# A change to a kernel

A Trainium2 kernel in Tile. Each change is traced through the code before it is run; then its result is given, and at the end why.

## The inputs

From the reference program:

~~~python
kernel_name = 'mk_recurrent_d1_jaxref_r2_9a3359'
_drawn_inputs = setup_inputs
def setup_inputs(seed: int=0):
    np.random.seed(seed)
    _w = jnp.asarray
    def _L0_attn_setup():
        import jax, jax.numpy as jnp
        import numpy as np
        D_MODEL = 512
        N_HEADS = 16
        D_K = D_MODEL // N_HEADS
        WINDOW = 256
        NEG_INF = -1e+30
        key = jax.random.key(seed)
        ks = jax.random.split(key, 9)
        d = D_MODEL
        scale = 0.02
        return {'x': jax.random.normal(ks[0], (1, 1024, d), dtype=jnp.float32), 'Wq': jax.random.normal(ks[1], (d, d), dtype=jnp.float32) * scale, 'bq': jax.random.normal(ks[2], (d,), dtype=jnp.float32) * scale, 'Wk': jax.random.normal(ks[3], (d, d), dtype=jnp.float32) * scale, 'bk': jax.random.normal(ks[4], (d,), dtype=jnp.float32) * scale, 'Wv': jax.random.normal(ks[5], (d, d), dtype=jnp.float32) * scale, 'bv': jax.random.normal(ks[6], (d,), dtype=jnp.float32) * scale, 'Wo': jax.random.normal(ks[7], (d, d), dtype=jnp.float32) * scale, 'bo': jax.random.normal(ks[8], (d,), dtype=jnp.float32) * scale}
    _L0_attn_in = _L0_attn_setup()
    def _L0_ffn_setup():
        import jax, jax.numpy as jnp
        import numpy as np
        MAX_VAL = 100.0
        key = jax.random.key(seed)
        k1, k2, k3 = jax.random.split(key, 3)
        B, S, D_IN, D_OUT = (4, 4096, 512, 512)
        x = jax.random.normal(k1, (B, S, D_IN), dtype=jnp.float32)
        weights = jax.random.normal(k2, (D_OUT, D_IN), dtype=jnp.float32)
        scale = jnp.ones((D_OUT,), dtype=jnp.float32)
        bias = jax.random.normal(k3, (D_OUT,), dtype=jnp.float32)
        return {'x': x, 'weights': weights, 'scale': scale, 'bias': bias}
    _L0_ffn_in = _L0_ffn_setup()
    _d = {'L0_attn_x': _L0_attn_in['x'], 'L0_attn_Wq': _L0_attn_in['Wq'], 'L0_attn_bq': _L0_attn_in['bq'], 'L0_attn_Wk': _L0_attn_in['Wk'], 'L0_attn_bk': _L0_attn_in['bk'], 'L0_attn_Wv': _L0_attn_in['Wv'], 'L0_attn_bv': _L0_attn_in['bv'], 'L0_attn_Wo': _L0_attn_in['Wo'], 'L0_attn_bo': _L0_attn_in['bo'], 'L0_ffn_weights': _L0_ffn_in['weights'], 'L0_ffn_scale': _L0_ffn_in['scale'], 'L0_ffn_bias': _L0_ffn_in['bias']}
    _x0 = _d['L0_attn_x']
    _d['L0_attn_x'] = jax.random.normal(jax.random.fold_in(jax.random.key(seed), 1), (8, 1024, 512), dtype=_x0.dtype)
    del _x0
    return _d
def setup_inputs(seed=0):
    import zlib
    import numpy as np
    out = dict(_drawn_inputs(seed))
    spreads = {'L0_ffn_scale': (1.0, 0.2)}
    factors = {'L0_attn_bq': 22.212, 'L0_attn_bk': 64.0, 'L0_ffn_bias': 3.253}
    for name, (base, spread) in spreads.items():
        noise = np.random.default_rng([zlib.crc32(name.encode()), seed]).standard_normal(out[name].shape)
        drawn = base * np.exp(spread * noise) if base else spread * noise
        out[name] = jnp.asarray(drawn.astype(out[name].dtype))
    for name, factor in factors.items():
        out[name] = (out[name] * factor).astype(out[name].dtype)
    return out
~~~

## The kernel

This version passes the check below.

~~~python
import math
from contextlib import ExitStack
import concourse.bass as bass
import concourse.tile as tile
from concourse import mybir
from concourse.masks import make_identity
from concourse._compat import with_exitstack
F32 = mybir.dt.float32
BF16 = mybir.dt.bfloat16
AF = mybir.ActivationFunctionType
ALU = mybir.AluOpType
AX = mybir.AxisListType
P = 128
B = 8
L = 1024
D = 512
H = 16
DK = D // H
WINDOW = 256
NT = L // P
NC = D // P
NH = P // DK
HALF = 512
EPS = 1e-5
MAX_VAL = 100.0
MASKED = -1e30
LOWEST = -3.0e38
SCALE = 1.0 / math.sqrt(DK)
NW = L // WINDOW
MT = P // NW
assert MT == 32 and DK == 32 and NW == 4
S_QUADS = [
    [(4, 0, 512)],
    [(5, 0, 512)],
    [(6, 0, 512)],
    [(7, 0, 512)],
    [(7, 512, 1024)],
    [(4, 512, 640), (6, 512, 896)],
    [(5, 512, 768), (1, 0, 256)],
    [(3, 0, 512)],
    [(0, 0, 128), (2, 0, 384)],
]
T_QUADS = [
    [(1, 0, 0)],
    [(1, 1, 0)],
    [(1, 2, 0)],
    [(1, 3, 0)],
    [(1, 4, 0)],
    [(1, 5, 128), (1, 7, 384)],
    [(1, 6, 256), (0, 2, 256)],
    [(0, 0, 0)],
    [(0, 1, 128), (0, 3, 384)],
]
NQ = len(T_QUADS)
assert NQ == len(S_QUADS)
FIRST = {1: 0, 0: 6}
LAST = {1: 6, 0: 8}
TOTAL = {1: 0, 0: 7}
@with_exitstack
def tile_gated_window_attention(
    ctx: ExitStack,
    tc: tile.TileContext,
    x: bass.AP,
    wq: bass.AP,
    bq: bass.AP,
    wk: bass.AP,
    bk: bass.AP,
    wv: bass.AP,
    bv: bass.AP,
    wo: bass.AP,
    bo: bass.AP,
    fw: bass.AP,
    fscale: bass.AP,
    fbias: bass.AP,
    out: bass.AP,
):
    nc = tc.nc
    PSUM = bass.MemoryType.PSUM
    def pool(name, bufs, **kw):
        return ctx.enter_context(tc.tile_pool(name=name, bufs=bufs, **kw))
    const = pool("const", 1)
    xpool = pool("xpool", 4)
    xres = pool("xres", 2)
    seq = pool("seq", 2)
    vpool = pool("vpool", 16)
    qk = pool("qk", 3)
    heads = pool("heads", 4)
    probs = pool("probs", 2)
    total = pool("total", 1)
    tmp = pool("tmp", 6)
    parts = pool("parts", 1)
    rows_p = pool("rows", 2)
    small = pool("small", 4)
    spill = pool("spill", 2, space=bass.MemoryType.DRAM)
    ps_q = pool("ps_q", 1, space=PSUM)
    ps_a = pool("ps_a", 2, space=PSUM)
    ps_t = pool("ps_t", 2, space=PSUM)
    def bank(name, dtype=F32, n=512):
        return ps_t.tile([P, n], dtype, tag="bank", name=name)
    def temp(name):
        return tmp.tile([P, D], F32, tag="tmp", name=name)
    def tokens(a, b, it):
        return a[b].rearrange("(w m) d -> m w d", w=NW)[it * MT : (it + 1) * MT]
    xt = {}
    def load_x(b, it):
        t = xpool.tile([P, D], F32, tag="x", name=f"x_{b}_{it}")
        nc.sync.dma_start(t, tokens(x, b, it))
        xt[b, it] = t
    for it in range(4):
        load_x(0, it)
    ident = const.tile([P, P], F32, name="ident")
    make_identity(nc, ident)
    identb = const.tile([P, P], BF16, name="identb")
    nc.vector.tensor_copy(identb, ident)
    neg_half = const.tile([P, 4], F32, name="neg_half")
    nc.gpsimd.memset(neg_half, -0.5)
    ones = const.tile([P, DK], F32, name="ones")
    nc.gpsimd.memset(ones, 1.0)
    neg1 = const.tile([P, P], BF16, name="neg1")
    nc.gpsimd.memset(neg1, -1.0)
    after = const.tile([P, P], BF16, name="after")
    place_of = const.tile([P, P], BF16, name="place_of")
    stage = const.tile([P, P], F32, name="stage")
    nc.gpsimd.memset(after, 0.0)
    nc.gpsimd.memset(stage, 0.0)
    for h in range(NH):
        nc.vector.tensor_copy(
            stage[h * MT : (h + 1) * MT, :].rearrange("r (m w) -> r m w", w=NW),
            ident[h * MT : (h + 1) * MT, h * MT : (h + 1) * MT].unsqueeze(2).to_broadcast([MT, MT, NW]),
        )
        rows = after[h * MT : (h + 1) * MT, :].rearrange("r (m w) -> r m w", w=NW)
        nc.gpsimd.affine_select(
            out=rows, in_=rows, compare_op=ALU.is_ge, fill=MASKED, base=0,
            pattern=[[-1, MT], [0, NW]], channel_multiplier=1,
        )
    nc.vector.tensor_copy(place_of, stage)
    bq_c = const.tile([P, NC], F32, name="bq_c")
    bk_c = const.tile([P, NC], F32, name="bk_c")
    bv_c = const.tile([P, NC], F32, name="bv_c")
    with nc.allow_non_contiguous_dma(reason="three 2 KiB bias vectors, once"):
        for t, src in ((bq_c, bq), (bk_c, bk), (bv_c, bv)):
            nc.scalar.dma_start(t, src.rearrange("(c p) -> p c", p=P))
    rows = {}
    for name, src in (("bo", bo), ("fscale", fscale), ("fbias", fbias)):
        t = const.tile([P, D], F32, name=f"{name}_r")
        nc.scalar.dma_start(t, src.partition_broadcast(P))
        rows[name] = t
    wT = {}
    copies = [0]
    def evacuate(dst, src):
        copies[0] += 1
        if copies[0] % 2:
            nc.vector.tensor_copy(dst, src)
        else:
            nc.scalar.copy(dst, src)
    staged = {}
    def fetch_weight(name, src, where, tag):
        st = where.tile([P, NC, D], F32, tag=tag, name=f"{name}_st")
        for half in range(2):
            nc.scalar.dma_start(
                st[:, half * 2 : half * 2 + 2, :],
                src[half * 2 * P : (half + 1) * 2 * P, :].rearrange("(o p) d -> p o d", p=P),
            )
        staged[name] = st
    def turn_weight(name):
        st = staged.pop(name)
        dst = const.tile([P, NC, D], BF16 if name == "fw" else F32, name=f"{name}T")
        for c in range(NC):
            ps = bank(f"{name}T_{c}")
            for o in range(NC):
                nc.tensor.transpose(
                    ps[:, o * P : (o + 1) * P], st[:, o, c * P : (c + 1) * P], ident
                )
            if name == "fw":
                sg = temp(f"sign_{c}")
                nc.vector.tensor_scalar(sg, ps, 0.0, 2.0, ALU.is_ge, ALU.mult)
                nc.vector.tensor_scalar(dst[:, c, :], sg, -1.0, None, ALU.add)
            elif name == "wo":
                nc.vector.tensor_scalar(dst[:, c, :], ps, 0.5, None, ALU.mult)
            else:
                evacuate(dst[:, c, :], ps)
        wT[name] = dst
    xnT = {}
    def norm_work(b, half):
        its = range(4 * half, 4 * half + 4)
        mv, rstd, xn = {}, {}, {}
        def stats(i, it):
            if i == 0:
                mv[0] = small.tile([P, 4, 2], F32, tag="mv", name=f"mv_{b}_{half}")
            st = small.tile([P, 6], F32, tag="st", name=f"st_{b}_{it}")
            nc.vector.bn_stats(st, xt[b, it])
            nc.vector.bn_aggr(mv[0][:, i, :], st)
        def scale():
            rstd[0] = small.tile([P, 4], F32, tag="rstd", name=f"rstd_{b}_{half}")
            nc.vector.tensor_scalar(rstd[0], mv[0][:, :, 1], EPS, None, ALU.add)
            nc.gpsimd.tensor_tensor(rstd[0], rstd[0], neg_half, ALU.pow)
        def normalise(i, it):
            xn[it] = temp(f"xn_{b}_{it}")
            nc.vector.tensor_scalar(
                xn[it], xt.pop((b, it)), mv[0][:, i, 0:1], rstd[0][:, i : i + 1],
                ALU.subtract, ALU.mult,
            )
        def turn(i, it):
            if (b, half) not in xnT:
                xnT[b, half] = seq.tile([P, NC, HALF], F32, tag="xnT", name=f"xnT_{b}_{half}")
            ps = bank(f"xnT_ps_{b}_{it}")
            x = xn.pop(it)
            for c in range(NC):
                nc.tensor.transpose(ps[:, c * P : (c + 1) * P], x[:, c * P : (c + 1) * P], ident)
            nc.scalar.copy(
                xnT[b, half][:, :, i * P : (i + 1) * P], ps.rearrange("p (c t) -> p c t", c=NC)
            )
        ahead = [(0, lambda i=i, it=it: stats(i, it)) for i, it in enumerate(its)]
        ahead.append((0, scale))
        then = [
            ((0, lambda i=i, it=it: normalise(i, it)), (0.5, lambda i=i, it=it: turn(i, it)))
            for i, it in enumerate(its)
        ]
        return ahead, then
    def xn_cols(b, it):
        return xnT[b, it // 4][:, :, (it % 4) * P : (it % 4 + 1) * P]
    vt, qt, kt, gd = {}, {}, {}, {}
    def product(name, pairs, cost, after):
        hold = []
        def chunk(i, n, pair):
            if i == 0:
                hold.append(bank(name))
            lhsT, rhs = pair()
            nc.tensor.matmul(hold[0], lhsT=lhsT, rhs=rhs, start=(i == 0), stop=(i == n - 1))
            if i == n - 1:
                after(hold[0])
        n = len(pairs)
        return [(cost, lambda i=i, pair=pair: chunk(i, n, pair)) for i, pair in enumerate(pairs)]
    def values_work(b, it):
        def after(ps):
            vt[b, it] = vpool.tile([P, D], F32, tag="v", name=f"v_{b}_{it}")
            nc.scalar.copy(vt[b, it], ps)
        return product(
            f"v_ps_{b}_{it}",
            [(lambda c=c: (xn_cols(b, it)[:, c, :], wT["wv"][:, c, :])) for c in range(NC)],
            0.86,
            after,
        )
    def heads_work(b, g, half, which):
        w, bias, into = {"q": ("wq", bq_c, qt), "k": ("wk", bk_c, kt)}[which]
        def after(ps):
            if (b, g) not in into:
                into[b, g] = qk.tile([P, L], F32, tag=which, name=f"{which}_{b}_{g}")
            nc.scalar.activation(
                into[b, g][:, half * HALF : (half + 1) * HALF], ps, AF.Identity,
                bias=bias[:, g : g + 1], scale=1.0,
            )
        return product(
            f"{which}_ps_{b}_{g}_{half}",
            [
                (lambda c=c: (wT[w][:, c, g * P : (g + 1) * P], xnT[b, half][:, c, :]))
                for c in range(NC)
            ],
            0.86,
            after,
        )
    def gate_work(b, it):
        part, y, t = {}, {}, {}
        def split(k):
            if k == 0:
                for i in range(3):
                    part[i] = parts.tile([P, NC, P], BF16, tag=f"x{i}", name=f"x{i}_{b}_{it}")
                part["rest"] = parts.tile([P, NC, P], F32, tag="rest", name=f"rest_{b}_{it}")
            src = xn_cols(b, it) if k == 0 else part["rest"]
            nc.vector.tensor_copy(part[k], src)
            nc.gpsimd.tensor_tensor(
                part["rest"] if k == 0 else part[2], src, part[k], ALU.subtract
            )
        def after(ps):
            y[0] = temp(f"y_{b}_{it}")
            nc.vector.tensor_tensor(y[0], ps, rows["fscale"], ALU.mult)
            nc.gpsimd.tensor_tensor(y[0], y[0], rows["fbias"], ALU.add)
        def squash():
            nc.vector.tensor_scalar(y[0], y[0], MAX_VAL, -MAX_VAL, ALU.min, ALU.max)
            t[0] = temp(f"t_{b}_{it}")
            nc.scalar.activation(t[0], y[0], AF.Tanh, scale=0.5)
        def finish():
            nc.vector.scalar_tensor_tensor(t[0], t[0], 1.0, y[0], ALU.add, ALU.mult)
            if b not in gd:
                gd[b] = spill.tile([NT, P, D], F32, tag="g", name=f"g_{b}")
            nc.sync.dma_start(gd[b][it], t[0])
        main = product(
            f"y_ps_{b}_{it}",
            [(lambda i=i, c=c: (part[i][:, c, :], wT["fw"][:, c, :])) for i in range(3) for c in range(NC)],
            0.22,
            after,
        )
        return [(0, lambda: split(0)), (0, lambda: split(1))], main, [(0, squash), (0, finish)]
    def gates_work(b, its):
        units = [gate_work(b, it) for it in its]
        work = []
        for i, (pre, main, post) in enumerate(units):
            if i == 0:
                work += [pre[0], (0.3, lambda: None), pre[1], (0.3, lambda: None)]
            behind = list(units[i - 1][2]) if i else []
            front = list(units[i + 1][0]) if i + 1 < len(units) else []
            for k, atom in enumerate(main):
                work.append(atom)
                if k == 3 and behind:
                    work.append(behind[0])
                if k == 9 and behind:
                    work.append(behind[1])
            work += front[:1] + [(0.3, lambda: None)] + front[1:] + [(0.3, lambda: None)]
        work += [(0.9, lambda: None), units[-1][2][0], (0.9, lambda: None), units[-1][2][1]]
        return work
    mt = const.tile([P, NT, P], BF16, name="mt")
    nc.gpsimd.memset(mt, 0.0)
    pm = const.tile([P, 2, NT, NH], F32, name="pm")
    nc.gpsimd.memset(pm, LOWEST)
    shift = {}
    def quad(name):
        return ps_q.tile([P, NH, 512], F32, tag="quad", name=name)
    def head_rows(h):
        return slice(h * DK, (h + 1) * DK)
    def maxima_quad(b, g, n):
        sc = quad(f"s_{b}_{g}_{n}")
        at = 0
        for i, lo, hi in S_QUADS[n]:
            own = lo <= i * P < hi
            w = hi - lo
            for h in range(NH):
                nc.tensor.matmul(
                    sc[:, h, at : at + w],
                    lhsT=qt[b, g][head_rows(h), i * P : (i + 1) * P],
                    rhs=kt[b, g][head_rows(h), lo:hi],
                    start=(at == 0),
                    stop=not own,
                    skip_group_check=True,
                )
            if own:
                for h in range(NH):
                    nc.tensor.matmul(
                        sc[:, h, at + w - P : at + w],
                        lhsT=place_of[head_rows(h), :],
                        rhs=after[head_rows(h), :],
                        start=False,
                        stop=True,
                        skip_group_check=True,
                    )
            at += w
        at = 0
        for i, lo, hi in S_QUADS[n]:
            w = hi - lo
            nc.vector.tensor_reduce(
                pm[:, 0 if lo == 0 else 1, i, :], sc[:, :, at : at + w], AX.X, ALU.max
            )
            at += w
    def shift_parts(half):
        its = slice(half * 4, half * 4 + 4)
        m = small.tile([P, 4, NH], F32, tag="m", name="m")
        nc.vector.tensor_tensor(m, pm[:, 0, its, :], pm[:, 1, its, :], ALU.max)
        piece = mt.rearrange("p i (h r) -> p i h r", h=NH)[:, its]
        nc.vector.tensor_copy(piece[:, :, :, 0], m)
        nc.vector.tensor_tensor(m, m, piece[:, :, :, 0], ALU.subtract)
        nc.vector.tensor_copy(piece[:, :, :, 1], m)
        nc.vector.tensor_tensor(piece[:, :, :, 2], m, piece[:, :, :, 1], ALU.subtract)
    def shift_rows(b, g, half):
        ps = bank(f"mT_ps_{b}_{g}_{half}", BF16)
        for i in range(4):
            nc.tensor.transpose(ps[:, i * P : (i + 1) * P], mt[:, half * 4 + i, :], identb)
        t = rows_p.tile([P, HALF], BF16, tag=f"shift{half}", name=f"shift_{b}_{g}_{half}")
        nc.scalar.copy(t, ps)
        shift[b, g, half] = t
    def segments(n):
        at, segs = 0, []
        for f, j, lo in T_QUADS[n]:
            segs.append((f, j, lo, HALF - lo, at))
            at += HALF - lo
        return segs, at
    pts = {}
    def probs_quad(b, g, n):
        segs, width = segments(n)
        sc = quad(f"t_{b}_{g}_{n}")
        for k, (f, j, lo, w, at) in enumerate(segs):
            q0 = f * HALF + lo
            for h in range(NH):
                nc.tensor.matmul(
                    sc[:, h, at : at + w],
                    lhsT=kt[b, g][head_rows(h), j * P : (j + 1) * P],
                    rhs=qt[b, g][head_rows(h), q0 : q0 + w],
                    start=(k == 0),
                    stop=False,
                    skip_group_check=True,
                )
        for f, j, lo, w, at in segs:
            if j * P >= f * HALF:
                for h in range(NH):
                    nc.tensor.matmul(
                        sc[:, h, at : at + P],
                        lhsT=after[head_rows(h), :],
                        rhs=place_of[head_rows(h), :],
                        start=False,
                        stop=False,
                        skip_group_check=True,
                    )
        for f, j, lo, w, at in segs:
            for h in range(NH):
                r = slice(h * DK, h * DK + 3)
                nc.tensor.matmul(
                    sc[:, h, at : at + w],
                    lhsT=neg1[r, :],
                    rhs=shift[b, g, f][r, lo : lo + w],
                    start=False,
                    stop=True,
                    skip_group_check=True,
                )
        into = [f for f in (0, 1) if TOTAL[f] == n]
        if into:
            pt = total.tile([P, NH, HALF], F32, tag=f"total{into[0]}", name=f"p_{b}_{g}_{n}")
        else:
            pt = probs.tile([P, NH, HALF], F32, tag="p", name=f"p_{b}_{g}_{n}")
        nc.scalar.activation(pt[:, :, :width], sc[:, :, :width], AF.Exp, scale=SCALE)
        pts[b, g, n] = pt
    av = {}
    aT = {}
    def attend_quad(b, g, n):
        segs, _ = segments(n)
        for k, (f, j, lo, w, at) in enumerate(segs):
            first = n == FIRST[f]
            if first:
                av[b, g, f] = ps_a.tile([P, HALF], F32, tag="av", name=f"av_{b}_{g}_{f}")
            for h in range(NH):
                nc.tensor.matmul(
                    av[b, g, f][head_rows(h), lo : lo + w],
                    lhsT=vt[b, j][:, g * P + h * DK : g * P + (h + 1) * DK],
                    rhs=pts[b, g, n][:, h, at : at + w],
                    start=first,
                    stop=(n == LAST[f] and all(s[0] != f for s in segs[k + 1 :])),
                    skip_group_check=True,
                )
    def add_probs(b, g, n):
        segs, _ = segments(n)
        for f, j, lo, w, at in segs:
            if n > TOTAL[f]:
                t = pts[b, g, TOTAL[f]][:, :, lo : lo + w]
                nc.gpsimd.tensor_tensor(t, t, pts[b, g, n][:, :, at : at + w], ALU.add)
        for f in (0, 1):
            if n == TOTAL[f]:
                for early in range(FIRST[f], n):
                    for f2, j, lo, w, at in segments(early)[0]:
                        if f2 == f:
                            t = pts[b, g, n][:, :, lo : lo + w]
                            nc.gpsimd.tensor_tensor(
                                t, t, pts[b, g, early][:, :, at : at + w], ALU.add
                            )
    inv = {}
    def sum_keys(b, g, f):
        ps = bank(f"sum_{b}_{g}_{f}")
        for h in range(NH):
            nc.tensor.matmul(
                ps[head_rows(h), :],
                lhsT=ones,
                rhs=pts[b, g, TOTAL[f]][:, h, :],
                start=True,
                stop=True,
                skip_group_check=True,
            )
        inv[b, g, f] = temp(f"r_{b}_{g}_{f}"), ps
    def invert(b, g, f, part):
        r, ps = inv[b, g, f]
        cols = slice(part * P, (part + 1) * P)
        nc.vector.reciprocal(r[:, cols], ps[:, cols])
    def normalise_heads(b, g, f):
        aT[b, g, f] = heads.tile([P, HALF], F32, tag=f"a{f}", name=f"aT_{b}_{g}_{f}")
        nc.vector.tensor_tensor(aT[b, g, f], av[b, g, f], inv[b, g, f][0], ALU.mult)
    back = {}
    def output_work(b, it):
        def fetch():
            g = xres.tile([P, D], F32, tag="gb", name=f"gb_{b}_{it}")
            nc.sync.dma_start(g, gd[b][it])
            xr = xres.tile([P, D], F32, tag="xb", name=f"xb_{b}_{it}")
            nc.sync.dma_start(xr, tokens(x, b, it))
            back[it] = g, xr
        def after(ps):
            gb, xr = back.pop(it)
            s = temp(f"s_{b}_{it}")
            nc.vector.tensor_tensor(s, ps, rows["bo"], ALU.add)
            nc.gpsimd.tensor_tensor(s, s, gb, ALU.mult)
            nc.gpsimd.tensor_tensor(s, s, xr, ALU.add)
            nc.sync.dma_start(tokens(out, b, it), s)
        main = product(
            f"o_ps_{b}_{it}",
            [
                (lambda g=g: (aT[b, g, it // 4][:, (it % 4) * P : (it % 4 + 1) * P], wT["wo"][:, g, :]))
                for g in range(NC)
            ],
            0.86,
            after,
        )
        return (0, fetch), main
    def outputs_work(b, its):
        units = [output_work(b, it) for it in its]
        work = [units[0][0]]
        for i, (_, main) in enumerate(units):
            if i + 1 < len(units):
                work.append(units[i + 1][0])
            work += main
        return work
    def loads(b, its):
        return [(0, lambda it=it: load_x(b, it)) for it in its]
    def mix(main, light):
        out, n = [], len(main)
        for i, atom in enumerate(main):
            lo, hi = i * len(light) // n, (i + 1) * len(light) // n
            out += light[lo:hi]
            out.append(atom)
        return out
    def flat(pairs):
        return [atom for pair in pairs for atom in pair]
    def qk_half(b, g, half):
        return heads_work(b, g, half, "q") + heads_work(b, g, half, "k")
    def beside(b, g):
        more = b + 1 < B
        if g == 0:
            work = qk_half(b, 2, 0) + qk_half(b, 2, 1)
            if b > 0:
                work = work[:8] + outputs_work(b - 1, (4, 5, 6, 7)) + work[8:]
                work += outputs_work(b - 1, (0, 1, 2, 3))
            else:
                work += gates_work(b, range(4))
            return work
        gates = list(range(4 if b == 0 else 0, NT))
        if not more:
            return {1: qk_half(b, 3, 0) + qk_half(b, 3, 1) + gates_work(b, gates[:2]),
                    2: gates_work(b, gates[2:5]), 3: gates_work(b, gates[5:])}[g]
        if g == 1:
            ahead, then = norm_work(b + 1, 0)
            first = [it for it in gates if it < 4]
            work = loads(b + 1, range(4)) + qk_half(b, 3, 0)
            work = mix(work + (gates_work(b, first) if first else []), ahead)
            rest = qk_half(b, 3, 1) + gates_work(b, [it for it in gates if it >= 4])
            return work + mix(rest, flat(then) + loads(b + 1, range(4, 8)))
        if g == 2:
            ahead, then = norm_work(b + 1, 1)
            v = [values_work(b + 1, it) for it in range(4)]
            work = v[0] + v[1] + qk_half(b + 1, 0, 0)
            return ahead + mix(work, flat(then)) + qk_half(b + 1, 0, 1) + v[2] + v[3]
        work = qk_half(b + 1, 1, 0) + qk_half(b + 1, 1, 1)
        for it in range(4, NT):
            work += values_work(b + 1, it)
        return work
    class Beside:
        def __init__(self, work):
            self.work = list(work)
            self.cost = sum(c for c, _ in self.work)
            self.spent = 0.0
        def fill(self, share):
            while self.work and self.spent + self.work[0][0] / 2 <= share * self.cost + 1e-9:
                c, fn = self.work.pop(0)
                self.spent += c
                fn()
        def finish(self):
            self.fill(2.0)
    ctx.enter_context(tc.manual_schedule())
    fetch_weight("wk", wk, probs, "p")
    fetch_weight("wq", wq, probs, "p")
    fetch_weight("wv", wv, total, "total1")
    fetch_weight("fw", fw, total, "total0")
    for half in range(2):
        ahead, then = norm_work(0, half)
        for _, fn in ahead + flat(then):
            fn()
        if half == 0:
            for it in range(4, NT):
                load_x(0, it)
            turn_weight("wk")
    turn_weight("wq")
    fetch_weight("wo", wo, probs, "p")
    for _, fn in heads_work(0, 0, 0, "k") + heads_work(0, 0, 1, "q"):
        fn()
    start = heads_work(0, 0, 1, "k") + heads_work(0, 0, 0, "q")
    start += [(1.8, lambda: turn_weight("wv"))]
    for it in range(NT):
        start += values_work(0, it)
        if it == 3:
            start += [(1.8, lambda: turn_weight("fw"))]
    start += qk_half(0, 1, 0) + qk_half(0, 1, 1)
    start += [(1.8, lambda: turn_weight("wo"))]
    start = Beside(start)
    for n in range(NQ):
        maxima_quad(0, 0, n)
        start.fill((n + 1) / NQ)
        if n == 6:
            shift_parts(1)
        if n == 7:
            shift_rows(0, 0, 1)
    shift_parts(0)
    start.finish()
    bvb = probs.tile([P, NC, P], F32, tag="p", name="bvb")
    nc.vector.tensor_copy(bvb, bv_c.unsqueeze(2).to_broadcast([P, NC, P]))
    ps = bank("bo_ps")
    for c in range(NC):
        nc.tensor.matmul(
            ps, lhsT=bvb[:, c, :], rhs=wT["wo"][:, c, :], start=(c == 0), stop=(c == NC - 1)
        )
    nc.vector.scalar_tensor_tensor(rows["bo"], rows["bo"], 0.5, ps, ALU.mult, ALU.add)
    steps = [(b, g, n) for b in range(B) for g in range(NC) for n in range(NQ)]
    side = None
    for s in range(len(steps) + 2):
        b, g, n = steps[s] if s < len(steps) else (B, 0, s - len(steps))
        live = s < len(steps)
        nxt = None if not live else (b, g + 1) if g + 1 < NC else (b + 1, 0)
        if nxt is not None and nxt[0] == B:
            nxt = None
        old = None if (b, g) == (0, 0) else (b, g - 1) if g else (b - 1, NC - 1)
        if live and n == 0:
            side = Beside(beside(b, g))
        if live:
            probs_quad(b, g, n)
        if n == LAST[1] + 2:
            sum_keys(b, g, 1)
            ending = (b, g, 1)
        elif n == 1 and old is not None:
            sum_keys(*old, 0)
            ending = (*old, 0)
        else:
            ending = None
        if n == 0 and live:
            shift_rows(b, g, 0)
        if n == LAST[1] + 1 and nxt is not None:
            shift_rows(*nxt, 1)
        if 0 < s <= len(steps):
            attend_quad(*steps[s - 1])
            add_probs(*steps[s - 1])
        if ending:
            invert(*ending, 0)
            invert(*ending, 1)
        if live:
            side.fill((n + 0.31) / NQ)
        if nxt is not None:
            maxima_quad(*nxt, n)
        if ending:
            invert(*ending, 2)
            invert(*ending, 3)
            normalise_heads(*ending)
        if nxt is not None and n == 6:
            shift_parts(1)
        if nxt is not None and n == 8:
            shift_parts(0)
        if live:
            if n == NQ - 1:
                side.finish()
            else:
                side.fill((n + 1) / NQ)
        if s >= len(steps):
            for _, fn in outputs_work(B - 1, (4, 5, 6, 7) if n == 0 else (0, 1, 2, 3)):
                fn()
_INS = [
    "L0_attn_x",
    "L0_attn_Wq",
    "L0_attn_bq",
    "L0_attn_Wk",
    "L0_attn_bk",
    "L0_attn_Wv",
    "L0_attn_bv",
    "L0_attn_Wo",
    "L0_attn_bo",
    "L0_ffn_weights",
    "L0_ffn_scale",
    "L0_ffn_bias",
]
_OUTS = [((B, L, D), "float32")]
def kernel(**inputs):
    import numpy as _np
    import concourse.bacc as _bacc
    import concourse.tile as _tile
    from concourse import mybir as _mybir
    from concourse.bass_utils import run_bass_kernel_spmd as _run
    nc = _bacc.Bacc("TRN2", target_bir_lowering=False, num_devices=1)
    arrays, args = {}, []
    for name in _INS:
        a = _np.ascontiguousarray(inputs[name])
        arrays[f"in_{name}_dram"] = a
        args.append(
            nc.dram_tensor(
                f"in_{name}_dram", a.shape, _mybir.dt.from_np(a.dtype), kind="ExternalInput"
            ).ap()
        )
    for i, (shape, dtype) in enumerate(_OUTS):
        dt = _mybir.dt.from_np(_np.dtype(dtype))
        args.append(nc.dram_tensor(f"out_{i}_dram", shape, dt, kind="ExternalOutput").ap())
    with _tile.TileContext(nc) as tc:
        tile_gated_window_attention(tc, *args)
    r = _run(nc, [arrays], core_ids=[0])
    got = tuple(r.results[0][f"out_{i}_dram"] for i in range(len(_OUTS)))
    return got[0]
~~~

## The check

Each version is built for the chip and then run in the instruction-level simulator with its race detector on. The run must end, and the outputs must be finite and agree with the reference within bounds. A version can fail by a data race, a semaphore race, a deadlock, NaN or inf, wrong values, a read of memory that it has not written, or a refusal by the build. The simulator fills memory that was never written with NaN and refuses most reads of bytes that still belong to an earlier tile. Tile gives a tile its slot at its first write; tiles of one tag take their slots in the order in which the code first writes them, while other ready work may be reordered; a deadlock over slots is found when the kernel is built.

## Change 1, to the kernel above

~~~diff
--- before.py
+++ after.py
@@ -183,7 +183,7 @@
     xnT = {}
     def norm_work(b, half):
         its = range(4 * half, 4 * half + 4)
-        mv, rstd, xn = {}, {}, {}
+        mv, rstd, shift_by, xn = {}, {}, {}, {}
         def stats(i, it):
             if i == 0:
                 mv[0] = small.tile([P, 4, 2], F32, tag="mv", name=f"mv_{b}_{half}")
@@ -194,11 +194,14 @@
             rstd[0] = small.tile([P, 4], F32, tag="rstd", name=f"rstd_{b}_{half}")
             nc.vector.tensor_scalar(rstd[0], mv[0][:, :, 1], EPS, None, ALU.add)
             nc.gpsimd.tensor_tensor(rstd[0], rstd[0], neg_half, ALU.pow)
+            shift_by[0] = small.tile([P, 4], F32, tag="nmr", name=f"nmr_{b}_{half}")
+            nc.gpsimd.tensor_tensor(shift_by[0], mv[0][:, :, 0], rstd[0], ALU.mult)
+            nc.gpsimd.tensor_scalar(shift_by[0], shift_by[0], -1.0, None, ALU.mult)
         def normalise(i, it):
             xn[it] = temp(f"xn_{b}_{it}")
-            nc.vector.tensor_scalar(
-                xn[it], xt.pop((b, it)), mv[0][:, i, 0:1], rstd[0][:, i : i + 1],
-                ALU.subtract, ALU.mult,
+            nc.scalar.activation(
+                xn[it], xt.pop((b, it)), AF.Identity,
+                bias=shift_by[0][:, i : i + 1], scale=rstd[0][:, i : i + 1],
             )
         def turn(i, it):
             if (b, half) not in xnT:
@@ -210,13 +213,12 @@
             nc.scalar.copy(
                 xnT[b, half][:, :, i * P : (i + 1) * P], ps.rearrange("p (c t) -> p c t", c=NC)
             )
-        ahead = [(0, lambda i=i, it=it: stats(i, it)) for i, it in enumerate(its)]
-        ahead.append((0, scale))
-        then = [
-            ((0, lambda i=i, it=it: normalise(i, it)), (0.5, lambda i=i, it=it: turn(i, it)))
-            for i, it in enumerate(its)
-        ]
-        return ahead, then
+        return (
+            [lambda i=i, it=it: stats(i, it) for i, it in enumerate(its)],
+            scale,
+            [lambda i=i, it=it: normalise(i, it) for i, it in enumerate(its)],
+            [lambda i=i, it=it: turn(i, it) for i, it in enumerate(its)],
+        )
     def xn_cols(b, it):
         return xnT[b, it // 4][:, :, (it % 4) * P : (it % 4 + 1) * P]
     vt, qt, kt, gd = {}, {}, {}, {}
@@ -264,10 +266,10 @@
         def split(k):
             if k == 0:
                 for i in range(3):
-                    part[i] = parts.tile([P, NC, P], BF16, tag=f"x{i}", name=f"x{i}_{b}_{it}")
+                    part[i] = parts.tile([P, NC, P], BF16, tag=f"x{i}", name=f"x{i}_{b}_{it}", bufs=2)
                 part["rest"] = parts.tile([P, NC, P], F32, tag="rest", name=f"rest_{b}_{it}")
             src = xn_cols(b, it) if k == 0 else part["rest"]
-            nc.vector.tensor_copy(part[k], src)
+            nc.scalar.copy(part[k], src)
             nc.gpsimd.tensor_tensor(
                 part["rest"] if k == 0 else part[2], src, part[k], ALU.subtract
             )
@@ -275,8 +277,8 @@
             y[0] = temp(f"y_{b}_{it}")
             nc.vector.tensor_tensor(y[0], ps, rows["fscale"], ALU.mult)
             nc.gpsimd.tensor_tensor(y[0], y[0], rows["fbias"], ALU.add)
+            nc.gpsimd.tensor_scalar(y[0], y[0], MAX_VAL, -MAX_VAL, ALU.min, ALU.max)
         def squash():
-            nc.vector.tensor_scalar(y[0], y[0], MAX_VAL, -MAX_VAL, ALU.min, ALU.max)
             t[0] = temp(f"t_{b}_{it}")
             nc.scalar.activation(t[0], y[0], AF.Tanh, scale=0.5)
         def finish():
@@ -290,24 +292,7 @@
             0.22,
             after,
         )
-        return [(0, lambda: split(0)), (0, lambda: split(1))], main, [(0, squash), (0, finish)]
-    def gates_work(b, its):
-        units = [gate_work(b, it) for it in its]
-        work = []
-        for i, (pre, main, post) in enumerate(units):
-            if i == 0:
-                work += [pre[0], (0.3, lambda: None), pre[1], (0.3, lambda: None)]
-            behind = list(units[i - 1][2]) if i else []
-            front = list(units[i + 1][0]) if i + 1 < len(units) else []
-            for k, atom in enumerate(main):
-                work.append(atom)
-                if k == 3 and behind:
-                    work.append(behind[0])
-                if k == 9 and behind:
-                    work.append(behind[1])
-            work += front[:1] + [(0.3, lambda: None)] + front[1:] + [(0.3, lambda: None)]
-        work += [(0.9, lambda: None), units[-1][2][0], (0.9, lambda: None), units[-1][2][1]]
-        return work
+        return lambda: split(0), lambda: split(1), main, squash, finish
     mt = const.tile([P, NT, P], BF16, name="mt")
     nc.gpsimd.memset(mt, 0.0)
     pm = const.tile([P, 2, NT, NH], F32, name="pm")
@@ -492,58 +477,96 @@
             0.86,
             after,
         )
-        return (0, fetch), main
-    def outputs_work(b, its):
-        units = [output_work(b, it) for it in its]
-        work = [units[0][0]]
-        for i, (_, main) in enumerate(units):
-            if i + 1 < len(units):
-                work.append(units[i + 1][0])
-            work += main
-        return work
-    def loads(b, its):
-        return [(0, lambda it=it: load_x(b, it)) for it in its]
-    def mix(main, light):
-        out, n = [], len(main)
-        for i, atom in enumerate(main):
-            lo, hi = i * len(light) // n, (i + 1) * len(light) // n
-            out += light[lo:hi]
-            out.append(atom)
-        return out
-    def flat(pairs):
-        return [atom for pair in pairs for atom in pair]
-    def qk_half(b, g, half):
-        return heads_work(b, g, half, "q") + heads_work(b, g, half, "k")
+        return fetch, main
+    class Block:
+        def __init__(self, at, main):
+            self.at, self.main, self.head, self.tail = at, main, [], []
+        def work(self):
+            return [(0, fn) for fn in self.head] + self.main + self.tail
+    blocks = []
+    def plan(b, g):
+        at, more = (b, g), b + 1 < B
+        def near(i, by):
+            return blocks[min(max(i + by, 0), len(blocks) - 1)]
+        def qk(bb, gg, half, *between):
+            for i, which in enumerate("qk"):
+                blocks.append(Block(at, heads_work(bb, gg, half, which)))
+                if between:
+                    between[i]()
+        def v(it):
+            blocks.append(Block(at, values_work(b + 1, it)))
+        def o(it):
+            fetch, main = output_work(b - 1, it)
+            blocks.append(Block(at, main))
+            blocks[-2].head.append(fetch)
+        def gate(bb, it):
+            pre0, pre1, main, squash, finish = gate_work(bb, it)
+            blocks.append(Block(at, main))
+            i = len(blocks) - 1
+            near(i, -3).head.append(pre0)
+            near(i, -1).head.append(pre1)
+            later.append((i + 2, squash))
+            later.append((i + 4, finish))
+        def norm(half, i):
+            stats, scale, normalise, turn = norm_work(b + 1, half)
+            for k in range(4):
+                near(i, -5 + k // 2).head.append(stats[k])
+            near(i, -3).head.append(scale)
+            for k in range(4):
+                near(i, -1 + k // 2).head.append(normalise[k])
+                near(i, k // 2).tail.append((0.5, turn[k]))
+        n0 = len(blocks)
+        if g == 0:
+            for half in range(2):
+                if b == 0:
+                    qk(b, 2, half, lambda: gate(0, 2 * half), lambda: gate(0, 2 * half + 1))
+                else:
+                    qk(b, 2, half)
+                    for it in range(4):
+                        o((1 - half) * 4 + it)
+            if more:
+                for it in range(4):
+                    blocks[-4 + it].head.append(lambda it=it: load_x(b + 1, it))
+        elif g == 1:
+            qk(b, 3, 0)
+            gate(b, 4)
+            qk(b, 3, 1, lambda: gate(b, 5), lambda: gate(b, 6) if more else None)
+            if more:
+                norm(0, n0 + 3)
+                v(0)
+                gate(b, 7)
+                v(1)
+                for it in range(4, NT):
+                    blocks[n0 + 5].tail.append((0, lambda it=it: load_x(b + 1, it)))
+        elif not more:
+            for k in range(8):
+                if k == 3:
+                    gate(b, g + 4)
+                blocks.append(Block(at, [(0.5, lambda: None)]))
+        elif g == 2:
+            v(2)
+            qk(b + 1, 0, 0)
+            v(3)
+            qk(b + 1, 0, 1)
+            v(4)
+            v(5)
+            norm(1, n0 + 2)
+        else:
+            for half in range(2):
+                qk(b + 1, 1, half, lambda: None, lambda: gate(b + 1, 2 * half))
+                v(6 + half)
+                gate(b + 1, 2 * half + 1)
+    later = []
+    for b in range(B):
+        for g in range(NC):
+            plan(b, g)
+    for i, fn in later:
+        if i < len(blocks):
+            blocks[i].head.append(fn)
+        else:
+            blocks[-1].tail.append((0, fn))
     def beside(b, g):
-        more = b + 1 < B
-        if g == 0:
-            work = qk_half(b, 2, 0) + qk_half(b, 2, 1)
-            if b > 0:
-                work = work[:8] + outputs_work(b - 1, (4, 5, 6, 7)) + work[8:]
-                work += outputs_work(b - 1, (0, 1, 2, 3))
-            else:
-                work += gates_work(b, range(4))
-            return work
-        gates = list(range(4 if b == 0 else 0, NT))
-        if not more:
-            return {1: qk_half(b, 3, 0) + qk_half(b, 3, 1) + gates_work(b, gates[:2]),
-                    2: gates_work(b, gates[2:5]), 3: gates_work(b, gates[5:])}[g]
-        if g == 1:
-            ahead, then = norm_work(b + 1, 0)
-            first = [it for it in gates if it < 4]
-            work = loads(b + 1, range(4)) + qk_half(b, 3, 0)
-            work = mix(work + (gates_work(b, first) if first else []), ahead)
-            rest = qk_half(b, 3, 1) + gates_work(b, [it for it in gates if it >= 4])
-            return work + mix(rest, flat(then) + loads(b + 1, range(4, 8)))
-        if g == 2:
-            ahead, then = norm_work(b + 1, 1)
-            v = [values_work(b + 1, it) for it in range(4)]
-            work = v[0] + v[1] + qk_half(b + 1, 0, 0)
-            return ahead + mix(work, flat(then)) + qk_half(b + 1, 0, 1) + v[2] + v[3]
-        work = qk_half(b + 1, 1, 0) + qk_half(b + 1, 1, 1)
-        for it in range(4, NT):
-            work += values_work(b + 1, it)
-        return work
+        return [atom for block in blocks if block.at == (b, g) for atom in block.work()]
     class Beside:
         def __init__(self, work):
             self.work = list(work)
@@ -562,9 +585,12 @@
     fetch_weight("wv", wv, total, "total1")
     fetch_weight("fw", fw, total, "total0")
     for half in range(2):
-        ahead, then = norm_work(0, half)
-        for _, fn in ahead + flat(then):
+        stats, scale, normalise, turn = norm_work(0, half)
+        for fn in stats + [scale]:
             fn()
+        for k in range(4):
+            normalise[k]()
+            turn[k]()
         if half == 0:
             for it in range(4, NT):
                 load_x(0, it)
@@ -579,7 +605,8 @@
         start += values_work(0, it)
         if it == 3:
             start += [(1.8, lambda: turn_weight("fw"))]
-    start += qk_half(0, 1, 0) + qk_half(0, 1, 1)
+    for half in range(2):
+        start += heads_work(0, 1, half, "q") + heads_work(0, 1, half, "k")
     start += [(1.8, lambda: turn_weight("wo"))]
     start = Beside(start)
     for n in range(NQ):
@@ -612,6 +639,10 @@
             side = Beside(beside(b, g))
         if live:
             probs_quad(b, g, n)
+        if n == 1 and live:
+            shift_rows(b, g, 0)
+        if n == 8 and nxt is not None:
+            shift_rows(*nxt, 1)
         if n == LAST[1] + 2:
             sum_keys(b, g, 1)
             ending = (b, g, 1)
@@ -620,10 +651,6 @@
             ending = (*old, 0)
         else:
             ending = None
-        if n == 0 and live:
-            shift_rows(b, g, 0)
-        if n == LAST[1] + 1 and nxt is not None:
-            shift_rows(*nxt, 1)
         if 0 < s <= len(steps):
             attend_quad(*steps[s - 1])
             add_probs(*steps[s - 1])
@@ -631,7 +658,7 @@
             invert(*ending, 0)
             invert(*ending, 1)
         if live:
-            side.fill((n + 0.31) / NQ)
+            side.fill((n + 0.27) / NQ)
         if nxt is not None:
             maxima_quad(*nxt, n)
         if ending:
@@ -648,8 +675,14 @@
             else:
                 side.fill((n + 1) / NQ)
         if s >= len(steps):
-            for _, fn in outputs_work(B - 1, (4, 5, 6, 7) if n == 0 else (0, 1, 2, 3)):
-                fn()
+            units = [output_work(B - 1, it) for it in ((4, 5, 6, 7) if n == 0 else (0, 1, 2, 3))]
+            for i, (fetch, main) in enumerate(units):
+                if i == 0:
+                    fetch()
+                if i < 3:
+                    units[i + 1][0]()
+                for _, fn in main:
+                    fn()
 _INS = [
     "L0_attn_x",
     "L0_attn_Wq",
~~~

### Trace

1. The hunks in order.
- `norm_work`: new `small` tag `nmr`; normalisation moves to ACT; four callables or lists are returned.
- `gate_work`: `x0`..`x2` get `bufs=2`, the split copies move to ACT, the clamp moves to GpSimd; `gates_work` goes.
- `plan`/`Block` replace `beside`'s lists; this touches tags `tmp`, `rest`, `xnT`, `x`, `v`, `q`, `k`, `gb`, `g`, `bank`.
- The prologue calls the new lists.
- `shift_rows` moves to n=1 and n=8, ahead of `sum_keys`; the fill share becomes 0.27.
- The final outputs are unrolled.

2. New operands. `bias=shift_by[0][:, i : i + 1]` and `scale=rstd[0][:, i : i + 1]` are [128,1] fp32 in SBUF, and the Trainium skill (ScalarE: Activation LUTs) allows both as per-partition pointers. `shift_by` is mean·rstd, then times -1, both on GpSimd from SBUF. The result x·rstd − mean·rstd equals the old value up to fp32 rounding. Core k reads only partitions it wrote itself. The GpSimd clamp works on `y[0]`, an SBUF temp, after `fbias` is added, so no PSUM operand reaches GpSimd. Values close.

3. Space grows by 3072 B (x tags) and 128 B (`nmr`), so it is added in bytes per partition. Const: 2304 small tiles, 6144 rows, 36864 weights, 2048 `mt`, 256 `pm`: 47616. Pools: xpool 8192, xres 8192, seq 16384, v 32768, qk 24576, heads 16384, probs 16384, total 16384, tmp 12288, parts 6144+2048, rows 4096, small 4·(32+32+32+32+64)=768. The sum is 212224. The usable figure is about 208 KiB, so it fits by about 600 B, a thin margin.

4. Does `rest` (one slot) get overwritten early? `pre0` sits at i−3, `pre1` at i−1. For b=0, g=0 the gates are blocks 1, 3, 5, 7. Block 0's head holds pre0(0), pre1(0), pre0(1); block 2's holds pre1(1), then pre0(2). In g=1 the gates are n0+2, +4, +6, +8; head n0+1 holds pre1(4), then pre0(5). In g=3 they are 2, 4, 7, 9; head 6 holds pre1(2), then pre0(3). `rest` is always read before its successor. For `x0`, pre0(2) at block 2 needs x0_0, whose main ran in block 1. Two slots suffice.

5. Are all gates and values made once? Batch 0 does gates 0–3 in g=0; later batches do them in the previous batch's g=3. Gates 4–7 are in g=1, except that b=7 puts 6 and 7 in g=2 and g=3, at block 3 of nine. Its last finish is then block 7, inside that list. Values are 0,1 in g=1; 2,3,4,5 in g=2; 6,7 in g=3. Complete.

6. Norm order for half 0, `norm(0, n0 + 3)`: stats at n0−2 and n0−1, scale at n0, normalise at n0+2 and n0+3, turns at the tails of n0+3 and n0+4. Loads sit in the last four heads of g=0, and load 3 is appended to head n0−1 before stats 2,3. `xnT[b+1,0]` takes the slot of `xnT[b,0]`, last read by `qk(b,3,0)` at n0 and n0+1. `v(0)` at n0+7 follows the turns. For half 1, stats are at n0+7 and n0+8, after the loads at n0+5's tail; turns end at g=2's block 3, before `qk(b+1,0,1)` at blocks 4,5 and `v(4)`. The old `xnT[b,1]` is last read by pre0(7) at n0+5. No unwritten read.

7. Ring `tmp`, six slots: can seven be live? `y` lives from block i to i+4, `t` from i+2 to i+4. In b=0, g=1, gate 3 is block n0−1, so finish(3) is at n0+3. Head n0+2 makes xn0 and xn1; its main makes y4. Head n0+3 runs normalise 2 and 3 first, since finish(3) comes from `later`. Code order gives y3, t3, xn0, xn1, y4, xn2, then xn3: seven. This needs following.

8. xn3's write on ACT must wait for y3 or t3. Their release is `nc.vector.scalar_tensor_tensor(t[0], t[0], 1.0, y[0]...)` on VectorE. That needs only t3's Tanh, issued on ACT at head n0+1, and no VectorE work before it needs xn3. It first-writes no `tmp` tile, so the first-write order of the tag does not hold it back. VectorE can run it while ACT waits; it is ready work that may go ahead. No cycle, provided `manual_schedule` keeps engines independent; its body is left out.

9. A worse case is an `r` tile held at the same time, because `normalise_heads` comes after PE work that may need ACT. `r` is live over the first fill of n=1 and n=8. Side cost of g=1, b=0 is about 33.2; head n0+3 lies at 9.52, reached at n=2's second fill (0.333·33.2=11.1), not at its first (8.4). `r` is gone. In g=2 (29.5), heads at 3.44 run in n=1's first fill (4.16): y7, t7, r, xn0, xn1 make five. Head 2 at 6.88 runs at n=2: y7, t7 and four xn make six. Late gates at n=8 hold three plus `r`. Later batches have no gate in g=0, so n0+3 holds four xn and y4. Only step 8's case exceeds six.

10. `bank`, two slots. At n=1 an open product may hold one; `shift_rows` takes the other, freed by `nc.scalar.copy(t, ps)`, and then `sum_keys` takes it. ACT work ahead of that copy depends on no later PE work. During the fill the products rotate through one bank, their evacuations waiting on nothing later. This closes.

11. Are the shift rows still timely? `shift_rows(b,g,0)` at n=1 reads `mt` half 0, next rewritten at n=8; its first reader is `probs_quad` at n=6. `shift_rows(*nxt,1)` at n=8 follows `shift_parts(1)` at n=6 and precedes the next n=0. Both fit.

12. Outputs. In g=0 for b>0, `o(4)` begins at block 2, after aT f=1 was written at n=8 before. `o(0)` begins at block 8 of 12, about n=6, after `normalise_heads(*old)` at n=1. Fetches lead by one block, so `gb` needs two slots. `gd[b+1]` is first written in g=3 of b, after `gd[b-1]` was read in g=0. The q/k slots follow the old three-deep order: (b,2), (b,3), (b+1,0), (b+1,1) in g=0..3. The final loop fetches one ahead and runs after `normalise_heads`.

13. Weighing. No operand, order or value fault was found. The riskiest access is xn3's first write in b=0, g=1, a seventh `tmp` tile ahead of finish(3); it closes on that VectorE instruction, which waits on nothing behind xn3. If the builder ran the work of all engines strictly in one code order it would be a deadlock at build. The thin space margin is second. The forecast is a pass.

Verdict before the run: it passes the check (chance of passing: 69 in 100).

### Result

The version passed the check. It also gave the right result on a Trainium2 chip.

## Why change 1 passed

A near version deadlocked:

~~~text
DeadlockException: Deadlock detected!
Tile mT_ps_0_2_1_1691 (needed by I-1692, InstMatmult from kernel.py::350) is waiting for a slot of tag 'bank' of pool 'ps_t' (bufs=2); all of that tag's slots are held by sum_0_1_1_1685, y_ps_0_7_1646.
If the tiles on a line above must be live at the same time, raise bufs= for their tag or give some of them another tag.
  line 717, in kernel: with _tile.TileContext(nc) as tc:
~~~

From that version to this one:

~~~diff
--- before.py
+++ after.py
@@ -540,5 +540,8 @@
                     blocks[n0 + 5].tail.append((0, lambda it=it: load_x(b + 1, it)))
         elif not more:
-            gate(b, g + 4)
+            for k in range(8):
+                if k == 3:
+                    gate(b, g + 4)
+                blocks.append(Block(at, [(0.5, lambda: None)]))
         elif g == 2:
             v(2)
@@ -637,4 +640,8 @@
         if live:
             probs_quad(b, g, n)
+        if n == 1 and live:
+            shift_rows(b, g, 0)
+        if n == 8 and nxt is not None:
+            shift_rows(*nxt, 1)
         if n == LAST[1] + 2:
             sum_keys(b, g, 1)
@@ -645,8 +652,4 @@
         else:
             ending = None
-        if n == 1 and live:
-            shift_rows(b, g, 0)
-        if n == 8 and nxt is not None:
-            shift_rows(*nxt, 1)
         if 0 < s <= len(steps):
             attend_quad(*steps[s - 1])
~~~

The weak place is tag "bank", two slots, at n=1 and n=8. A product may be open there, its remaining matmuls still unissued, and both the shift transposes and the key sums want a bank.

The near version issued `sum_keys` first. Its message names the holders, `sum_0_1_1_1685` and `y_ps_0_7_1646`, and the waiter, `mT_ps_0_2_1_1691`: b=0, g=1, n=8.

The code gives the likely cycle. The sum bank is freed by `invert(*ending, 3)`, which sits on VectorE behind the `tensor_reduce` of `maxima_quad`. That reduce needs matmuls issued on TensorE after the waiting transposes. The y bank needs its last matmul, also later on TensorE. Neither slot can come free.

In the passing version `shift_rows(*nxt, 1)` stands before `sum_keys(b, g, 1)`. The mT tile takes the second slot and `nc.scalar.copy(t, ps)` frees it without later TensorE work; the sum then takes it.

The kernel before the change kept sum first but ran the shifts at n=0 and at `LAST[1] + 1`, so the two never met in one step.

The deciding rule, that under `tc.manual_schedule()` each engine issues its instructions in the order written, so that transposes waiting for one of the two slots hold back all later TensorE work, is `manual_schedule`'s; the two slots and their holders come from the message; the cycle comes from the code.

The trace in hindsight. Step 10 decided it: shift tile first, freed by its ACT copy, sum second. It spells this out for n=1 only; the near version died at n=8. Step 13 ranked a `tmp` access as riskiest instead.

Step 6 is false: "last read by pre0(7) at n0+5". pre0(7) is in that block's head; the k product of `qk(b, 3, 1)`, the main of n0+5, reads `xnT[b,1]` afterwards.

Step 8 is false in "Their release is": that instruction last reads y3, while t3 is last read by `nc.sync.dma_start(gd[b][it], t[0])`.

The byte sum of step 3 recounts to 212224. The accepted build settles that space doubt and the seven `tmp` tiles of step 7. Step 8 leaned on the unprinted `manual_schedule`.

To carry over. When helpers that take tiles from one small PSUM tag are moved into the same step, list who holds each slot, including a product left open, and put first the tile whose release needs no later TensorE work.
